# A change to a kernel

A Trainium2 kernel in raw Bass. Each change is traced through the code before it is run; then its result is given, and at the end why.

## The inputs

From the reference program:

~~~python
kernel_name = 'mk_conv_attn_hybrid_d2_conv_nchw256_r4_ddac19'
~~~

The reference program's inputs, by name, type and shape:

~~~text
x: float32 [4, 64, 56, 56]
L0_conv_w1c: float32 [32, 64]
L0_conv_b1c: float32 [32]
L0_conv_w2c: float32 [32, 64]
L0_conv_b2c: float32 [32]
L0_conv_w3c: float32 [64, 64]
L0_conv_b3c: float32 [64]
L0_conv_bn1_g: float32 [32]
L0_conv_bn1_b: float32 [32]
L0_conv_bn1_m: float32 [32]
L0_conv_bn1_v: float32 [32]
L0_conv_cw1: float32 [32, 32]
L0_conv_bn2_g: float32 [32]
L0_conv_bn2_b: float32 [32]
L0_conv_bn2_m: float32 [32]
L0_conv_bn2_v: float32 [32]
L0_conv_cw2: float32 [8, 32]
L0_conv_cw2_b: float32 [8]
L1_attn_att_w: float32 [192]
L1_attn_z_w: float32 [64, 128]
L1_attn_z_b: float32 [64]
L1_attn_r_w: float32 [64, 128]
L1_attn_r_b: float32 [64]
L1_attn_f_w: float32 [64, 128]
L1_attn_f_b: float32 [64]
L1_ffn_Wg: float32 [64, 8]
L1_ffn_bg: float32 [8]
L1_ffn_W1: float32 [8, 64, 256]
L1_ffn_b1: float32 [8, 256]
L1_ffn_W2: float32 [8, 256, 64]
L1_ffn_b2: float32 [8, 64]
~~~

## The kernel

This version passes the check below. Parts that the changes do not touch are left out, as marked.

~~~python
from contextlib import ExitStack
import numpy as np
import concourse.bass as bass
from concourse import mybir
F32 = mybir.dt.float32
F16 = mybir.dt.float16
ALU = mybir.AluOpType
ACT = mybir.ActivationFunctionType
AX = mybir.AxisListType
B, C, H, W = 4, 64, 56, 56
PIX = H * W
PAIRS = B // 2
K, PAD = 7, 3
HP, WP = H + 2 * PAD, W + 2 * PAD
CR = 32
NH, SP = 8, 8
NQ = 4
ROWS = 8
CH = ROWS * W
NCH = H // ROWS
STEPS = 2 * K
WROWS = ROWS + K - 1
WIN = WROWS * WP
PADDED = HP * WP
STAGE = PADDED + 4
BANK = 512
EPS = 1e-5
def taps(j):
    return j // 2, NQ * (j % 2), NQ if j % 2 == 0 else K - NQ
def columns(parts):
    at, out = 0, {}
    for name, n in parts:
        out[name] = (at, at + n)
        at += n
# ... lines 35 to 44 stand in the diff
            return ctx.enter_context(nc.sbuf_tensor(name, shape, dt))
        def sem(name):
            return ctx.enter_context(nc.semaphore(name))
        xin = sb("cp_xin", [128, PAIRS, PIX])
        xn = sb("cp_xn", [128, PAIRS, PIX])
        stats = sb("cp_stats", [128, PAIRS, NCH, 6])
# ... lines 51 to 76 left out
        def vec(name):
            a = CONV_COLS["vec"][0] + VEC[name]
            return cst[:, a:a + 1]
        def mat(name, i=0, n=128):
            a = CONV_COLS[name][0] + i * n
            return cst[:, a:a + n]
        with nc.Block() as block:
            @block.sync
            def _(sp):
                for t in range(PAIRS):
                    src = x[2 * t:2 * t + 2].rearrange("b c h w -> (b c) (h w)")
                    for a, cut in enumerate(CUTS):
                        sp.dma_start(xin[:, t, cut], src[:, cut]).then_inc(x_in[t][a], 16)
# ... lines 90 to 103 left out
            def _(v):
# ... lines 105 to 110 left out
                v.tensor_copy(half[:, 0:1], vec("mhalf"))
                v.tensor_copy(half[:, 1:2], vec("mhalf"))
                v.tensor_scalar(bnv[:, 0:1], vec("v1"), EPS, None, ALU.add)
                v.tensor_scalar(bnv[:, 1:2], vec("v2"), EPS, None, ALU.add).then_inc(var_ready, 1)
                v.wait_ge(rstd_ready, 1)
                link(v.tensor_tensor(tmp[:, 0:1], vec("g1"), bnv[:, 0:1], ALU.mult))
                link(v.tensor_tensor(tmp[:, 1:2], vec("g2"), bnv[:, 1:2], ALU.mult))
                link(v.tensor_tensor(tmp[:, 2:3], vec("b1"), vec("m1"), ALU.subtract))
                link(v.scalar_tensor_tensor(out=tmp[:, 2:3], in0=tmp[:, 2:3], scalar=tmp[:, 0:1],
                                            in1=vec("t1"), op0=ALU.mult, op1=ALU.add))
                link(v.tensor_tensor(tmp[:, 3:4], vec("b2"), tmp[:, 0:1], ALU.mult))
                link(v.tensor_tensor(vec("m2"), vec("m2"), tmp[:, 1:2], ALU.mult))
                link(v.tensor_tensor(vec("t2"), vec("t2"), vec("m2"), ALU.subtract))
                v.tensor_scalar(cwt[:, :], mat("cw1"), tmp[:, 1:2], None, ALU.mult).then_inc(bn_ready, 1)
                v.wait_ge(cw_turned, 1)
                v.tensor_copy(mat("cw1"), psx[:, 1, 0, 0:128]).then_inc(cw_copied, 1)
# ... lines 127 to 140 left out
                v.tensor_scalar(var[:, :], var[:, :], EPS, None, ALU.add).then_inc(var_ready, 1)
                v.wait_ge(rstd_ready, 2)
                for t in range(PAIRS):
                    v.tensor_scalar(xn[:, t, :], xin[:, t, :], gm[:, t, 0:1], rstd[:, t:t + 1],
                                    ALU.subtract, ALU.mult).then_inc(xn_ready, 1)
# ... lines 146 to 160 left out
            def _(act):
# ... lines 162 to 164 left out
                for k in range(NCH):
                    act.wait_ge(conv_done, k + 1)
                    ps = psx[:, k % 2, :, 0:CH]
                    rows = slice(PAD + k * ROWS, PAD + (k + 1) * ROWS)
                    act.activation(x1[:, k * CH:(k + 1) * CH], ps[:, 0, :], ACT.Identity,
                                   bias=tmp[:, 2:3], scale=tmp[:, 0:1]).then_inc(evac_done, 1)
                    act.activation(x2v[:, rows, PAD:PAD + W], ps[:, 1, :].rearrange("p (r c) -> p r c", c=W),
                                   ACT.Identity, bias=tmp[:, 3:4], scale=tmp[:, 0:1]).then_inc(evac_done, 1)
                    for s in range(2):
                        x3v = x3st[:, s, 0:PADDED].rearrange("p (r c) -> p r c", c=WP)
                        act.activation(x3v[:, rows, PAD:PAD + W],
                                       ps[:, 2 + s, :].rearrange("p (r c) -> p r c", c=W), ACT.Identity,
                                       bias=vec("b3b" if s else "b3a")).then_inc(evac_done, 1)
            @block.tensor
            def _(pe):
                pe.wait_ge(c_in, 16)
                pe.wait_ge(bn_ready, 1)
                pe.transpose(psx[:, 1, 0, 0:128], cwt[:, :], mat("ident")).then_inc(cw_turned, 1)
# ... lines 183 to 185 left out
                for k in range(NCH):
# ... lines 187 to 190 left out
                    for o, name, i in ((0, "w1", 0), (1, "w2", 0), (2, "w3", 0), (3, "w3", PAIRS)):
                        for t in range(PAIRS):
                            if k == 0 and o == 0:
                                pe.wait_ge(xn_ready, t + 1)
                            part = slice(64 * t, 64 * t + 64)
                            ins = pe.matmul(psx[part, k % 2, o, 0:CH], mat(name, i + t)[:, part],
                                            xn[:, t, k * CH:(k + 1) * CH], start=True, stop=True,
                                            tile_position=(0, 64 * t))
                    ins.then_inc(conv_done, 1)
def conv_main(nc, x, cst, front, win, x3_dram, x3_sent, conv_out, tres_in, last_in):
    with ExitStack() as ctx:
        def sb(name, shape, dt=F32):
            return ctx.enter_context(nc.sbuf_tensor(name, shape, dt))
        def psum(name, shape):
# ... lines 205 to 227 stand in the diff
        hrelu_done = sem("cm_hrelu_done")
# ... lines 229 to 292 stand in the diff
                            dst = bass.AP(tensor=conv_out.tensor, offset=r * PIX + c * CH,
# ... lines 294 to 542 stand in the diff
GROUP = 4
NG = -(-NT // GROUP)
E, HID = 8, 256
HT = E * HID // 128
EP = E // 2
BACK = 13
NORM = 112
TOK_COLS, TOK_N = columns([
    ("ident", 128), ("drop", 128), ("wx", 3 * 128), ("wa", 3 * C), ("den", 128), ("fold", C), ("tvec", 12)])
# ... lines 552 to 565 left out
def attention(nc, tok, tres, xa, xhat, xT, xs, vh, vl, wa, attn, tres_in, last_in, t1_dram, in_t, rden_dram):
    with ExitStack() as ctx:
        def sb(name, shape, dt=F32):
            return ctx.enter_context(nc.sbuf_tensor(name, shape, dt))
        def psum(name, shape):
            return ctx.enter_context(nc.psum_tensor(name, shape, F32))
        def sem(name):
            return ctx.enter_context(nc.semaphore(name))
# ... lines 574 to 586 left out
        rden = sb("at_rden", [128, CH])
# ... lines 588 to 592 left out
        mhalf = sb("at_mhalf", [128, 2 * NT])
# ... lines 594 to 613 left out
        back = sem("at_back")
# ... lines 615 to 625 left out
        top_done = sem("at_top_done")
# ... lines 627 to 631 left out
        exp_done = sem("at_exp_done")
        sum_done = sem("at_sum_done")
        sums_out = sem("at_sums_out")
        gathered = sem("at_gathered")
# ... lines 636 to 640 left out
        def mat(name, i=0, n=128):
            a = TOK_COLS[name][0] + i * n
            return tok[:, a:a + n]
        def vec(name):
            a = TOK_COLS["tvec"][0] + TVEC[name]
            return tok[:, a:a + 1]
# ... lines 647 to 681 left out
                def denominators(m, k, n):
                    sp.wait_ge(sums_out, n + 1)
                    for a in range(2):
                        sp.dma_start(halves[:, a, :],
                                     attn[64 * a + C - 1:64 * a + C, m, columns_of(k)]
                                     .rearrange("p (a n) -> p a n", n=DN)).then_inc(gathered, 16)
                    sp.wait_ge(inverted, n + 1)
                    sp.dma_start(rden_dram.rearrange("o (a n) -> (o a) n", n=DN), den[:, :]).then_inc(rden_sent, 16)
                    sp.wait_ge(rden_sent, (n + 1) * 16)
                    if not (isinstance(n, int) and n == 0):
                        sp.wait_ge(divided, n)
                    sp.dma_start(rden[:, :], rden_dram.broadcast_to([128, CH])).then_inc(rden_in, 16)
# ... lines 694 to 1008 left out
def gates_and_experts(nc, tok, ffn_c, wa, xhat, xT, attn, tres, in_t, t1_dram, out):
    with ExitStack() as ctx:
        def sb(name, shape, dt=F32):
            return ctx.enter_context(nc.sbuf_tensor(name, shape, dt))
        def sem(name):
            return ctx.enter_context(nc.semaphore(name))
        R = NT * 2
        NHB = 8
# ... lines 1017 to 1027 left out
        mhalf = sb("ge_mhalf", [128, R])
        lg = sb("ge_lg", [128, R, E])
# ... lines 1030 to 1032 left out
        hid = sb("ge_hid", [128, NHB, CH])
        wide = sb("ge_wide", [128, CH])
        part = sb("ge_part", [128, EP, CH])
# ... lines 1036 to 1064 left out
        back = sem("ge_back")
# ... lines 1066 to 1071 left out
        exp_done = sem("ge_exp_done")
# ... lines 1073 to 1079 left out
        wide_done = sem("ge_wide_done")
        wide_out = sem("ge_wide_out")
# ... lines 1082 to 1086 left out
        def mat(name, i=0, n=128):
            cols, tile = (FFN_COLS, ffn) if name in FFN_COLS else (TOK_COLS, tok)
            a = cols[name][0] + i * n
            return tile[:, a:a + n]
        def vec(name):
            a = TOK_COLS["tvec"][0] + TVEC[name]
            return tok[:, a:a + 1]
# ... lines 1094 to 1109 left out
        with nc.Block() as block:
# ... lines 1111 to 1120 left out
                def body(b, k, u, before):
                    sp.wait_ge(res_done, u + 1)
                    i = b % 2
                    sp.dma_start(bass.AP(tensor=out.tensor, offset=b * C * PIX + k * CH, ap=[[PIX, C], [1, CH]]),
                                 tres[64 * i:64 * i + 64, b // 2, columns_of(k)]).then_inc(sent, 16)
# ... lines 1126 to 1162 left out
                def logits(t):
                    pe.wait_ge(back_out, (t + 1) * NG)
                    for n in range(NT):
                        w = tile_tokens(n)
                        ins = pe.matmul(ps_n[0:w, 1, 16 * n:16 * n + 16], xhat[:, t, n * TT:n * TT + w],
                                        mat("wg", 0, 2 * E), start=True, stop=True)
                    ins.then_inc(logits_done, 1)
# ... lines 1170 to 1222 left out
                    def hidden(j):
                        n = order(j // HP2)[j % HP2][0]
                        behind = len(hidden_banks(b))
                        if b == 1 and isinstance(k, int) and j < 4:
                            behind = 2
                        if before or j >= behind:
                            pe.wait_ge(gelu_done, u * HT + j - behind + 1)
                        for h, w in enumerate((w1h, w1l)):
                            ins = pe.matmul(ps[:, hidden_bank(b, j), 0:CH], w[:, n * 128:(n + 1) * 128],
                                            own16[b // 2][:, b % 2, columns_of(k)], start=(h == 0), stop=(h == 1))
                        ins.then_inc(h_done, 1)
# ... lines 1234 to 1339 left out
                def body(b, k, u, before):
                    for j in range(HT):
                        n = order(j // HP2)[j % HP2][0]
                        act.wait_ge(h_done, u * HT + j + 1)
                        if before or j >= NHB:
                            act.wait_ge(o_done, u * EP + j // HP2 - 1)
                        act.activation(hid[:, j % NHB, :], ps[:, hidden_bank(b, j), 0:CH], ACT.Gelu,
                                       bias=mat("b1", n, 1)).then_inc(gelu_done, 1)
                        if b == 0:
                            aside(k, j)
# ... lines 1350 to 1486 left out
                        v.scalar_tensor_tensor(out=part[:, ep, :], in0=ps_o[:, ep % 2, 0:CH], scalar=mat("b2", ep, 1),
                                               in1=wide[:, :], op0=ALU.add,
                                               op1=ALU.mult).then_inc(part_done, 1)
# ... lines 1490 to 1499 left out
            def _(pool):
# ... lines 1501 to 1508 left out
                pool.tensor_tensor(lo[0], xhat[:, 0, :], hi[0], ALU.subtract).then_inc(split, 1)
                def body(b, k, u, before):
                    pool.wait_ge(part_done, u * EP + 2)
                    pool.tensor_tensor(total[:, 0, :], part[:, 0, :], part[:, 1, :], ALU.add).then_inc(sum_done, 1)
                    pool.wait_ge(part_done, u * EP + 3)
                    pool.wait_ge(sum_done, u * 3 + 1)
                    pool.tensor_tensor(total[:, 0, :], total[:, 0, :], part[:, 2, :], ALU.add).then_inc(sum_done, 1)
# ... lines 1516 to 1519 left out
                    pool.tensor_tensor(total[:, 1, :], total[:, 0, :], part[:, 3, :], ALU.add).then_inc(sum_done, 1)
# ... lines 1521 to 1527 left out
    def put(name, a, i=0):
        cols, out = (FFN_COLS, ffn) if name in FFN_COLS else (TOK_COLS, tok)
        at = cols[name][0] + i * a.shape[1]
        out[:a.shape[0], at:at + a.shape[1]] = a
# ... lines 1532 to 1565 left out
    v[:, TVEC["one"]] = np.tile(np.arange(C) == C - 1, 2)
# ... lines 1567 to 1574 left out
def build(nc, x, conv_c, tok_c, ffn_c, out):
    x3_dram = nc.dram_tensor("x3_dram", (B * NH, SP, STAGE), F32).ap()
    conv_out = nc.dram_tensor("conv_out", (B, C, PIX), F32).ap()
    t1_dram = nc.dram_tensor("t1_dram", (PAIRS, 128, PIX), F32).ap()
    rden_dram = nc.dram_tensor("rden_dram", (1, CH), F32).ap()
    with ExitStack() as whole:
        def sb(name, shape):
            return whole.enter_context(nc.sbuf_tensor(name, shape, F32))
        def sems(name, n):
            return [whole.enter_context(nc.semaphore(f"{name}{i}")) for i in range(n)]
        front = sb("front", [128, PIX + PADDED])
        win = sb("win", [128, 2, SP, WIN])
# ... lines 1587 to 1598 left out
        tres = tokens_of_front(front)
# ... lines 1600 to 1607 left out
def conv_constants(w):
    f = np.float32
    out = np.zeros((128, CONV_N), f)
    def put(name, a, i=0):
        at = CONV_COLS[name][0] + i * a.shape[1]
        out[:, at:at + a.shape[1]] = a
    for name, src in (("w1", w["L0_conv_w1c"]), ("w2", w["L0_conv_w2c"])):
# ... lines 1615 to 1620 left out
    for s in range(2):
        for t in range(PAIRS):
# ... lines 1623 to 1625 left out
            put("w3", m.reshape(128, 128), s * PAIRS + t)
    m = np.zeros((B, CR, B, CR), f)
    for b in range(B):
        m[b, :, b, :] = w["L0_conv_cw1"]
    put("cw1", m.reshape(128, 128))
    m = np.zeros((B, CR, B, NH), f)
    for b in range(B):
        m[b, :, b, :] = w["L0_conv_cw2"].T
    put("cw2", m.reshape(128, 32))
# ... lines 1635 to 1641 stand in the diff
            (("b1", "b1c"), ("b2", "b2c"), ("g1", "bn1_g"), ("t1", "bn1_b"), ("m1", "bn1_m"), ("v1", "bn1_v"),
             ("g2", "bn2_g"), ("t2", "bn2_b"), ("m2", "bn2_m"), ("v2", "bn2_v"))}
# ... lines 1644 to 1649 stand in the diff
        v[:, VEC[n]] = a
    put("vec", v)
    return out
def kernel(**inputs):
    import concourse.bacc as bacc
    from concourse.bass_utils import run_bass_kernel_spmd
    w = {n: np.asarray(a) for n, a in inputs.items()}
    tok_c, ffn_c = token_constants(w)
    arrays = {"x": np.ascontiguousarray(w["x"]), "conv_c": conv_constants(w), "tok_c": tok_c, "ffn_c": ffn_c}
# ... lines 1659 to 1664 left out
~~~

## The check

Each version is built for the chip and then run in the instruction-level simulator with its race detector on. The run must end, and the outputs must be finite and agree with the reference within bounds. A version can fail by a data race, a semaphore race, a deadlock, NaN or inf, wrong values, a read of memory that it has not written, or a refusal by the build. The simulator fills memory that was never written with NaN and refuses most reads of bytes that still belong to an earlier tile. The race detector takes semaphore waits and drains, with what follows from them, as order. Queue order serves between TensorE's matmuls and transposes, except in the row-tile case below; on another engine it does not order a compute instruction's write after an earlier compute instruction's read, whatever the distance. It also counts as data races, when nothing orders them, two engines on one PSUM bank and 32-partition quadrant, reads included; two matmuls from different row tiles of one tiling mode into one bank and quadrant; and two Pool instructions in which different Q7 cores both read or both write the same 16 partitions, the cores being counted from each operand's start partition. A wait on an engine's compute instruction covers its earlier compute instructions. Most reads of SBUF or PSUM bytes last written under another tensor's name are refused, padding included.

## Change 1, to the kernel above

~~~diff
--- before.py
+++ after.py
@@ -35,10 +35,11 @@
     return out, at
 CONV_COLS, CONV_N = columns([
     ("w1", PAIRS * 128), ("w2", PAIRS * 128), ("w3", 2 * PAIRS * 128), ("cw1", 128), ("cw2", 32),
-    ("pair_mean", 128), ("tap_sum", 32), ("tap_sum_all", 128), ("ident", 128),
+    ("pair_mean", 128), ("tap_in", 32), ("rot1", 128), ("rot2", 128), ("tap_sum_all", 128),
+    ("ident", 128),
     ("vec", 16)])
 VEC = {n: i for i, n in enumerate(
-    ["b1", "b2", "b3a", "b3b", "g1", "t1", "m1", "v1", "g2", "t2", "m2", "v2", "cw2b", "mhalf"])}
+    ["b1", "b2", "b3a", "b3b", "g1", "t1", "m1", "v1", "g2", "t2", "m2", "v2", "cw2b", "cw2b3", "mhalf"])}
 def conv_prepare(nc, x, consts, tok_c, cst, tok, x1, x2p, x3st, x3_dram, x3_sent):
     with ExitStack() as ctx:
         def sb(name, shape, dt=F32):
@@ -205,23 +206,23 @@
             return ctx.enter_context(nc.psum_tensor(name, shape, F32))
         def sem(name):
             return ctx.enter_context(nc.semaphore(name))
-        diff = sb("cm_diff", [128, 2, NQ, CH])
-        hid = sb("cm_hid", [128, 2, 2, 2, CH])
-        lg = sb("cm_lg", [128, 2, STEPS, CH])
-        prod = sb("cm_prod", [128, 2, NQ, CH])
-        top = sb("cm_top", [128, CH])
+        QCH = CH // NQ
+        EXT = QCH // 2
+        ND, RING = 3, 18
+        diff = sb("cm_diff", [128, ND, NQ, CH])
+        hid = sb("cm_hid", [128, 2, B, CH])
+        lg = sb("cm_lg", [128, RING, CH])
+        prod = sb("cm_prod", [128, 2, NQ, CH + EXT])
+        top = sb("cm_top", [128, 2, CH])
         topb = sb("cm_topb", [128, CH])
-        tq = sb("cm_tq", [32, 3, CH])
-        dsum = sb("cm_dsum", [128, CH])
-        QCH = CH // NQ
-        rden_q = sb("cm_rden_q", [128, QCH])
+        rden_q = sb("cm_rden_q", [128, 2, EXT])
         rden_d = sb("cm_rden_d", [128, NQ, QCH])
         rden = sb("cm_rden", [128, CH])
         cout = sb("cm_cout", [128, 2, CH])
-        ps_hid = psum("cm_ps_hid", [128, 2, 2, BANK])
+        ps_hid = psum("cm_ps_hid", [128, B, BANK])
         ps_lg = psum("cm_ps_lg", [128, BANK])
         ps_acc = psum("cm_ps_acc", [128, 2, BANK])
-        ps_den = psum("cm_ps_den", [128, BANK])
+        ps_ev = psum("cm_ps_ev", [128, BANK])
         sub_done = sem("cm_sub_done")
         relu_done = sem("cm_relu_done")
         hid_done = sem("cm_hid_done")
@@ -229,64 +230,58 @@
         logit_done = sem("cm_logit_done")
         logit_out = sem("cm_logit_out")
         run_done = sem("cm_run_done")
+        rot_done = sem("cm_rot_done")
         top_done = sem("cm_top_done")
         shift_done = sem("cm_shift_done")
-        exp_done = sem("cm_exp_done")
+        ev_done = sem("cm_ev_done")
+        ext_done = sem("cm_ext_done")
         win_in = [sem(f"cm_win_in{a}") for a in range(2)]
         prod_done = sem("cm_prod_done")
         acc_done = sem("cm_acc_done")
         acc_out = sem("cm_acc_out")
-        den_done = sem("cm_den_done")
-        den_out = sem("cm_den_out")
         rden_done = sem("cm_rden_done")
         rden_placed = sem("cm_rden_placed")
         wide_done = sem("cm_wide_done")
         wide_out = sem("cm_wide_out")
         out_done = sem("cm_out_done")
         out_sent = sem("cm_out_sent")
-        out_free = sem("cm_out_free")
         lanes_done = sem("cm_lanes_done")
-        gathered = sem("cm_gathered")
-        topb_done = sem("cm_topb_done")
-        TOPS = 3
-        SHIFT_D, EXP_D, SUM_D = 3, 4, 5
-        DEN_AT = SUM_D + 1
-        HALVES = 2 * STEPS
+        N = NCH * STEPS
+        SHIFT_D, SUM_D = 17, 18
+        LAST = STEPS - 1
+        FIRST_TURN, SECOND_TURN = LAST + 2, LAST + 3
+        OUT_D, WIDE_D, MUL_D = LAST + SUM_D + 1, LAST + SUM_D + 2, LAST + SUM_D + 3
+        TURNS = range(-1, N - STEPS + MUL_D + 1)
         def mat(name, n=128):
             a = CONV_COLS[name][0]
             return cst[:, a:a + n]
         def vec(name):
             a = CONV_COLS["vec"][0] + VEC[name]
             return cst[:, a:a + 1]
-        def schedule(eng, body):
-            body(0, 0, 0)
-            body(1, 1, 1)
-            with eng.Fori(0, (NCH - 3) // 2) as it:
-                body(it * 2 + 2, 0, None)
-                body(it * 2 + 3, 1, None)
-            body(NCH - 1, (NCH - 1) % 2, NCH - 1)
-            body(NCH, NCH % 2, NCH)
-            body(NCH + 1, (NCH + 1) % 2, NCH + 1)
+        def step_at(T, d):
+            return T - d if 0 <= T - d < N else None
+        def chunk_at(T, d):
+            c, k = divmod(T - d, STEPS)
+            return c if k == 0 and 0 <= c < NCH else None
+        def lane_bias(s):
+            return vec("cw2b" if taps(s % STEPS)[2] == NQ else "cw2b3")
         tres, xa = tokens_of_front(front), second_window(win)
-        def stage(i, par, known, j, d):
-            back, k = divmod(j - d, STEPS)
-            if known is not None and not 0 <= known + back < NCH:
-                return None
-            return i + back, (par + back) % 2, k
         with nc.Block() as block:
             @block.sync
             def _(sp):
-                sp.sem_inc(out_free, 1)
+                def fetch(t, cut, arrived):
+                    sp.dma_start(tres[:, t, cut], conv_out[2 * t:2 * t + 2].rearrange("b c n -> (b c) n")[:, cut]) \
+                        .then_inc(arrived, 16)
                 sp.wait_ge(x3_sent, 64)
-                def body(i, par, known):
-                    if known is None or known < NCH:
-                        if known is None or known >= 2:
-                            sp.wait_ge(prod_done, (i - 1) * HALVES)
-                        for q in range(NQ):
-                            src = bass.AP(tensor=x3_dram.tensor, offset=q + i * (ROWS * WP),
-                                          ap=[[SP * STAGE, B * NH], [STAGE, SP], [1, WIN]])
-                            sp.dma_start(win[32 * q:32 * q + 32, par, :, :], src).then_inc(win_in[par], 16)
-                    if known is None or known >= 2:
+                for i in range(NCH + 2):
+                    if i < NCH:
+                        if i >= 2:
+                            sp.wait_ge(prod_done, (i - 1) * 2 * STEPS)
+                        for b in range(B):
+                            src = bass.AP(tensor=x3_dram.tensor, offset=b * NH * SP * STAGE + i * (ROWS * WP),
+                                          ap=[[1, NQ], [SP * STAGE, NH], [STAGE, SP], [1, WIN]])
+                            sp.dma_start(win[32 * b:32 * b + 32, i % 2, :, :], src).then_inc(win_in[i % 2], 16)
+                    if i >= 2:
                         c = i - 2
                         sp.wait_ge(out_done, c + 1)
                         for r in range(4):
@@ -294,249 +289,231 @@
                                           ap=[[C * PIX, B], [SP * PIX, NH], [4 * PIX, 2], [1, CH]])
                             sp.dma_start(dst, cout[32 * r:32 * r + 32, :, :]).then_inc(out_sent, 16)
                         sp.wait_ge(out_sent, (c + 1) * 64)
-                        sp.sem_inc(out_free, 1)
-                    if known == NCH:
-                        sp.wait_ge(sub_done, NCH * STEPS)
-                        sp.wait_ge(prod_done, (NCH - 1) * HALVES)
+                    if i == NCH:
+                        sp.wait_ge(sub_done, N)
+                        sp.wait_ge(hid_done, N)
+                        sp.wait_ge(prod_done, (NCH - 1) * 2 * STEPS)
                         for t in range(PAIRS):
                             fetch(t, slice(0, PIX - CH), tres_in[t])
                             sp.dma_start(xa[:, t, :], x[2 * t:2 * t + 2].rearrange("b c h w -> (b c) (h w)")) \
                                 .then_inc(tres_in[t], 16)
-                def fetch(t, cut, arrived):
-                    sp.dma_start(tres[:, t, cut], conv_out[2 * t:2 * t + 2].rearrange("b c n -> (b c) n")[:, cut]) \
-                        .then_inc(arrived, 16)
-                schedule(sp, body)
                 for t in range(PAIRS):
                     fetch(t, slice(PIX - CH, PIX), last_in[t])
             @block.gpsimd
             def _(pool):
-                pool.memset(rden_d[:, :, :], 0.0).then_inc(lanes_done, 1)
-                pool.wait_ge(lanes_done, 1)
-                for a in range(2):
-                    pool.memset(lg[96:128, a, 1::2, :], 0.0).then_inc(lanes_done, 1)
+                def sub(s):
+                    c, k = divmod(s, STEPS)
+                    dy, x0, n = taps(k)
+                    if s >= ND:
+                        pool.wait_ge(hid_done, s - ND + 1)
+                    a = bass.AP(tensor=front, offset=c * CH, ap=[[PIX + PADDED, 128], [0, n], [1, CH]])
+                    b = bass.AP(tensor=front, offset=c * (ROWS * WP) + PIX + dy * WP + x0,
+                                ap=[[PIX + PADDED, 128], [1, n], [WP, ROWS], [1, W]])
+                    pool.tensor_tensor(diff[:, s % ND, 0:n, :].rearrange("p n (r c) -> p n r c", c=W),
+                                       a.rearrange("p n (r c) -> p n r c", c=W), b, ALU.subtract).then_inc(sub_done, 1)
+                def shift(s):
+                    c, k = divmod(s, STEPS)
+                    if k == 0:
+                        pool.wait_ge(top_done, 2 * c + 2)
+                    pool.tensor_tensor(lg[:, s % RING, :], lg[:, s % RING, :], topb[:, :],
+                                       ALU.subtract).then_inc(shift_done, 1)
+                for T in TURNS:
+                    if step_at(T, -1) is not None:
+                        sub(T + 1)
+                    if step_at(T, SHIFT_D) is not None:
+                        shift(T - SHIFT_D)
             @block.vector
             def _(v):
-                def sub(i, par, j, early):
-                    dy, x0, n = taps(j)
-                    if not early:
-                        v.wait_ge(hid_done, i * HALVES + 2 * (j - 1))
-                    a = bass.AP(tensor=front, offset=i * CH, ap=[[PIX + PADDED, 128], [0, n], [1, CH]])
-                    b = bass.AP(tensor=front, offset=i * (ROWS * WP) + PIX + dy * WP + x0,
-                                ap=[[PIX + PADDED, 128], [1, n], [WP, ROWS], [1, W]])
-                    v.tensor_tensor(diff[:, j % 2, 0:n, :].rearrange("p n (r c) -> p n r c", c=W),
-                                    a.rearrange("p n (r c) -> p n r c", c=W), b, ALU.subtract).then_inc(sub_done, 1)
-                def running(c, par, k):
-                    n = 32 * taps(k)[2]
-                    v.wait_ge(logit_out, c * STEPS + k + 1)
+                def running(s):
+                    c, k = divmod(s, STEPS)
+                    v.wait_ge(logit_out, s + 1)
                     if k == 0:
-                        v.tensor_copy(top[:, :], lg[:, par, k, :]).then_inc(run_done, 1)
+                        if c >= 2:
+                            v.wait_ge(rot_done, 2 * (c - 1))
+                        v.tensor_scalar(top[:, c % 2, :], ps_lg[:, 0:CH], lane_bias(s), None,
+                                        ALU.add).then_inc(run_done, 1)
                     else:
-                        v.wait_ge(run_done, c * STEPS + k)
-                        v.tensor_tensor(top[0:n, :], top[0:n, :], lg[0:n, par, k, :], ALU.max).then_inc(run_done, 1)
-                def across(c):
-                    v.wait_ge(gathered, c + 1)
-                    v.tensor_tensor(tq[:, 0, :], top[0:32, :], tq[:, 0, :], ALU.max).then_inc(top_done, 1)
-                    v.tensor_tensor(tq[:, 1, :], tq[:, 1, :], tq[:, 2, :], ALU.max).then_inc(top_done, 1)
-                    v.wait_ge(top_done, c * TOPS + 2)
-                    v.tensor_tensor(tq[:, 0, :], tq[:, 0, :], tq[:, 1, :], ALU.max).then_inc(top_done, 1)
-                def shift(c, par, k):
-                    n = 32 * taps(k)[2]
-                    if k == 0:
-                        v.wait_ge(topb_done, c + 1)
-                    v.tensor_tensor(lg[0:n, par, k, :], lg[0:n, par, k, :], topb[0:n, :],
-                                    ALU.subtract).then_inc(shift_done, 1)
-                def product(c, par, k, known_c):
+                        v.wait_ge(run_done, s)
+                        v.scalar_tensor_tensor(out=top[:, c % 2, :], in0=ps_lg[:, 0:CH], scalar=lane_bias(s),
+                                               in1=top[:, c % 2, :], op0=ALU.add, op1=ALU.max).then_inc(run_done, 1)
+                def across(c, turn):
+                    v.wait_ge(rot_done, 2 * c + turn + 1)
+                    if turn == 1 and c >= 1:
+                        v.wait_ge(shift_done, c * STEPS)
+                    v.tensor_tensor(topb[:, :] if turn else top[:, c % 2, :], ps_lg[:, 0:CH], top[:, c % 2, :],
+                                    ALU.max).then_inc(top_done, 1)
+                def product(s, hs):
+                    c, k = divmod(s, STEPS)
                     dy, x0, _ = taps(k)
-                    if known_c == 0 and k == 0:
-                        v.wait_ge(lanes_done, 3)
-                    if k == 0:
-                        v.wait_ge(win_in[par], window_count(c, par, known_c))
-                    v.wait_ge(exp_done, c * STEPS + k + 1)
-                    for hs in range(2):
-                        if not (known_c == 0 and k == 0):
-                            v.wait_ge(acc_done, c * HALVES + 2 * k + hs - 1)
-                        wv = win[:, par, 4 * hs:4 * hs + 4, dy * WP:(dy + ROWS) * WP] \
-                            .rearrange("p s (r c) -> p s r c", c=WP)[:, :, :, x0:x0 + W]
-                        ev = lg[:, par, k, :].unsqueeze(1).broadcast_to([128, 4, CH])
-                        v.tensor_tensor(prod[:, hs, :, :].rearrange("p s (r c) -> p s r c", c=W), wv,
-                                        ev.rearrange("p s (r c) -> p s r c", c=W), ALU.mult).then_inc(prod_done, 1)
-                def window_count(c, par, known_c):
-                    return 64 * (c // 2 + 1) if known_c is not None else (c - par) * 32 + 64
-                def output(c):
-                    v.wait_ge(wide_out, c + 1)
-                    v.tensor_tensor(cout[:, :, :], cout[:, :, :], rden[:, :].unsqueeze(1).broadcast_to([128, 2, CH]),
-                                    ALU.mult).then_inc(out_done, 1)
-                def body(i, par, known):
-                    for j in range(STEPS):
-                        at = stage(i, par, known, j, -1)
-                        if at:
-                            sub(*at, early=(known == 0 and at[2] < 2 and j < 2))
-                        at = stage(i, par, known, j, STEPS + SHIFT_D)
-                        if at:
-                            shift(*at)
-                        at = stage(i, par, known, j, 2)
-                        if at:
-                            running(*at)
-                        back = stage(i, par, known, j, STEPS + SUM_D)
-                        if back:
-                            product(*back, known_c=back[0] if known is not None else None)
-                        if at and j == 1:
-                            across(at[0])
-                        if j == DEN_AT + 3 and (known is None or known >= 2):
-                            output(i - 2)
-                        if j == DEN_AT and (known is None or known >= 2):
-                            v.wait_ge(den_out, i - 1)
-                            v.reciprocal(rden_q[:, :], rden_q[:, :]).then_inc(rden_done, 1)
-                sub(0, 0, 0, True)
-                schedule(v, body)
+                    if hs == 0:
+                        if k == 0:
+                            v.wait_ge(win_in[c % 2], 64 * (c // 2 + 1))
+                        v.wait_ge(ev_done, s + 1)
+                    if s >= 1:
+                        v.wait_ge(acc_done, 2 * (s - 1) + hs + 1)
+                    wv = win[:, c % 2, 4 * hs:4 * hs + 4, dy * WP:(dy + ROWS) * WP] \
+                        .rearrange("p s (r c) -> p s r c", c=WP)[:, :, :, x0:x0 + W]
+                    ev = ps_ev[:, 0:CH].unsqueeze(1).broadcast_to([128, 4, CH])
+                    v.tensor_tensor(prod[:, hs, :, 0:CH].rearrange("p s (r c) -> p s r c", c=W),
+                                    ev.rearrange("p s (r c) -> p s r c", c=W), wv, ALU.mult).then_inc(prod_done, 1)
+                v.memset(hid[96:128, 1, :, :], 0.0).then_inc(lanes_done, 1)
+                v.memset(rden_d[:, :, :], 0.0).then_inc(lanes_done, 1)
+                for T in TURNS:
+                    c = chunk_at(T, MUL_D)
+                    if c is not None:
+                        v.wait_ge(wide_out, c + 1)
+                        v.tensor_tensor(cout[:, :, :], cout[:, :, :],
+                                        rden[:, :].unsqueeze(1).broadcast_to([128, 2, CH]),
+                                        ALU.mult).then_inc(out_done, 1)
+                    c = chunk_at(T, WIDE_D)
+                    if c is not None:
+                        v.wait_ge(acc_out, c + 1)
+                        v.reciprocal(rden_q[:, :, :], rden_q[:, :, :]).then_inc(rden_done, 1)
+                    if step_at(T, 2) is not None:
+                        running(T - 2)
+                    if step_at(T, SUM_D) is not None:
+                        product(T - SUM_D, 0)
+                    for turn, d in ((1, SECOND_TURN), (0, FIRST_TURN)):
+                        c = chunk_at(T, d)
+                        if c is not None:
+                            across(c, turn)
+                    if step_at(T, SUM_D) is not None:
+                        product(T - SUM_D, 1)
             @block.scalar
             def _(act):
-                def front(i, par, j):
-                    n = taps(j)[2]
-                    act.wait_ge(sub_done, i * STEPS + j + 1)
-                    act.activation(diff[:, j % 2, 0:n, :], diff[:, j % 2, 0:n, :], ACT.Relu).then_inc(relu_done, 1)
-                def hidden(i, par, j, known):
-                    n = taps(j)[2]
-                    for a in range(2):
-                        m = min(2, n - 2 * a)
-                        act.wait_ge(hid_done, i * HALVES + 2 * j + a + 1)
-                        if not (known == 0 and j < 2):
-                            act.wait_ge(logit_done, i * STEPS + j - 1)
-                        act.activation(hid[:, j % 2, a, 0:m, :], ps_hid[:, a, 0:m, 0:CH], ACT.Relu,
-                                       bias=vec("t2")).then_inc(hrelu_done, 1)
-                def exponent(c, par, k):
-                    n = 32 * taps(k)[2]
-                    act.wait_ge(shift_done, c * STEPS + k + 1)
-                    act.activation(lg[0:n, par, k, :], lg[0:n, par, k, :], ACT.Exp).then_inc(exp_done, 1)
-                def logits(c, par, k, known_c):
-                    n = 32 * taps(k)[2]
-                    act.wait_ge(logit_done, c * STEPS + k + 1)
-                    if known_c is None or known_c >= 2:
-                        act.wait_ge(acc_done, (c - 2) * HALVES + 2 * k + 2)
-                    act.activation(lg[0:n, par, k, :], ps_lg[0:n, 0:CH], ACT.Identity,
-                                   bias=vec("cw2b")[0:n]).then_inc(logit_out, 1)
-                def gather(c):
-                    act.wait_ge(run_done, (c + 1) * STEPS)
-                    for q in range(1, NQ):
-                        ins = act.copy(tq[:, q - 1, :], top[32 * q:32 * q + 32, :])
-                    ins.then_inc(gathered, 1)
-                def scatter(c):
-                    if not (isinstance(c, int) and c == 0):
-                        act.wait_ge(shift_done, c * STEPS)
-                    act.wait_ge(top_done, (c + 1) * TOPS)
+                def front_relu(s):
+                    n = taps(s % STEPS)[2]
+                    act.wait_ge(sub_done, s + 1)
+                    act.activation(diff[:, s % ND, 0:n, :], diff[:, s % ND, 0:n, :], ACT.Relu).then_inc(relu_done, 1)
+                def hidden(s):
+                    n = 32 * taps(s % STEPS)[2]
+                    act.wait_ge(hid_done, s + 1)
+                    if s >= 2:
+                        act.wait_ge(logit_done, s - 1)
+                    act.activation(hid[0:n, s % 2, :, :], ps_hid[0:n, :, 0:CH], ACT.Relu,
+                                   bias=vec("t2")[0:n]).then_inc(hrelu_done, 1)
+                def logits(s):
+                    act.wait_ge(logit_done, s + 1)
+                    act.activation(lg[:, s % RING, :], ps_lg[:, 0:CH], ACT.Identity,
+                                   bias=lane_bias(s)).then_inc(logit_out, 1)
+                def exp_wide(s):
+                    act.wait_ge(shift_done, s + 1)
+                    if s >= 1:
+                        act.wait_ge(prod_done, 2 * s)
+                    act.activation(ps_ev[:, 0:CH], lg[:, s % RING, :], ACT.Exp).then_inc(ev_done, 1)
+                def exp_ext(s):
+                    if s >= 1:
+                        act.wait_ge(acc_done, 2 * s)
+                    act.activation(prod[:, :, :, CH:CH + EXT],
+                                   lg[:, s % RING, :].rearrange("p (r h n) -> p h r n", h=2, n=EXT),
+                                   ACT.Exp).then_inc(ext_done, 1)
+                def sums_out(c):
+                    act.wait_ge(acc_done, (c + 1) * 2 * STEPS)
+                    if c >= 1:
+                        act.wait_ge(out_sent, c * 64)
+                    act.copy(rden_q[:, :, :], ps_acc[:, :, CH:CH + EXT])
+                    act.copy(cout[:, :, :], ps_acc[:, :, 0:CH]).then_inc(acc_out, 1)
+                def place(c):
+                    act.wait_ge(rden_done, c + 1)
+                    if c == 0:
+                        act.wait_ge(lanes_done, 2)
+                    else:
+                        act.wait_ge(wide_done, c)
                     for q in range(NQ):
-                        ins = act.copy(topb[32 * q:32 * q + 32, :], tq[:, 0, :])
-                    ins.then_inc(topb_done, 1)
-                def body(i, par, known):
-                    for j in range(STEPS):
-                        at = stage(i, par, known, j, -1)
-                        if at:
-                            front(*at)
-                        at = stage(i, par, known, j, 0)
-                        if at:
-                            hidden(*at, known)
-                        at = stage(i, par, known, j, 3)
-                        if at and j == 2:
-                            scatter(at[0])
-                        if j == DEN_AT and (known is None or known >= 2):
-                            act.wait_ge(den_done, i - 1)
-                            act.copy(rden_q[:, :], ps_lg[:, 0:QCH]).then_inc(den_out, 1)
-                        if j == DEN_AT + 1 and (known is None or known >= 2):
-                            act.wait_ge(rden_done, i - 1)
-                            if known == 2:
-                                act.wait_ge(lanes_done, 1)
-                            for q in range(NQ):
-                                part = slice(32 * q, 32 * q + 32)
-                                ins = act.copy(rden_d[part, q, :], rden_q[part, :])
-                            ins.then_inc(rden_placed, 1)
-                        if j == DEN_AT + 2 and (known is None or known >= 2):
-                            act.wait_ge(wide_done, i - 1)
-                            act.copy(rden[:, :], ps_lg[:, 0:CH]).then_inc(wide_out, 1)
-                        at = stage(i, par, known, j, STEPS + EXP_D)
-                        if at:
-                            exponent(*at)
-                        at = stage(i, par, known, j, 1)
-                        if at:
-                            logits(*at, known_c=at[0] if known is not None else None)
-                        at = stage(i, par, known, j, 2)
-                        if at and j == 1:
-                            gather(at[0])
-                        if j == SUM_D - 1 and (known is None or known >= 2):
-                            act.wait_ge(acc_done, (i - 1) * HALVES)
-                            act.wait_ge(out_free, i - 1)
-                            act.copy(dsum[:, :], ps_den[:, 0:CH])
-                            act.copy(cout[:, :, :], ps_acc[:, :, 0:CH]).then_inc(acc_out, 1)
-                front(0, 0, 0)
-                schedule(act, body)
+                        part = slice(32 * q, 32 * q + 32)
+                        ins = act.copy(rden_d[part, q, :], rden_q[part, :, :].rearrange("p h n -> p (h n)"))
+                    ins.then_inc(rden_placed, 1)
+                def widened(c):
+                    act.wait_ge(wide_done, c + 1)
+                    if c >= 1:
+                        act.wait_ge(out_done, c)
+                    act.copy(rden[:, :], ps_lg[:, 0:CH]).then_inc(wide_out, 1)
+                for T in TURNS:
+                    if step_at(T, SUM_D) is not None:
+                        exp_wide(T - SUM_D)
+                    if step_at(T, -1) is not None:
+                        front_relu(T + 1)
+                    c = chunk_at(T, WIDE_D)
+                    if c is not None:
+                        place(c)
+                    if step_at(T, SUM_D) is not None:
+                        exp_ext(T - SUM_D)
+                    if step_at(T, 0) is not None:
+                        hidden(T)
+                    if c is not None:
+                        widened(c)
+                    c = chunk_at(T, OUT_D)
+                    if c is not None:
+                        sums_out(c)
+                    if step_at(T, 1) is not None:
+                        logits(T - 1)
             @block.tensor
             def _(pe):
-                def hidden(i, par, j, known):
-                    n = taps(j)[2]
-                    pe.wait_ge(relu_done, i * STEPS + j + 1)
-                    for a in range(2):
-                        m = min(2, n - 2 * a)
-                        if not (known == 0 and j == 0):
-                            pe.wait_ge(hrelu_done, i * HALVES + 2 * j + a - 1)
-                        for b in range(m):
-                            ins = pe.matmul(ps_hid[:, a, b, 0:CH], mat("cw1"), diff[:, j % 2, 2 * a + b, :],
-                                            start=True, stop=True)
-                        ins.then_inc(hid_done, 1)
-                def denominators(c):
-                    pe.wait_ge(acc_out, c + 1)
-                    for q in range(NQ):
-                        ins = pe.matmul(ps_lg[32 * q:32 * q + 32, 0:QCH], mat("tap_sum", 32),
-                                        dsum[:, q * QCH:(q + 1) * QCH], start=True, stop=True,
-                                        tile_position=(0, 32 * q))
-                    ins.then_inc(den_done, 1)
-                    pe.wait_ge(den_out, c + 1)
-                def widened(c):
+                def hidden(s):
+                    n = taps(s % STEPS)[2]
+                    if s >= 1:
+                        pe.wait_ge(hrelu_done, s)
+                    pe.wait_ge(relu_done, s + 1)
+                    for q in range(n):
+                        for b in range(B):
+                            rows = slice(32 * b, 32 * b + 32)
+                            ins = pe.matmul(ps_hid[32 * q:32 * q + 32, b, 0:CH], mat("cw1")[rows, 32 * b:32 * b + 32],
+                                            diff[rows, s % ND, q, :], start=True, stop=True,
+                                            tile_position=(32 * b, 32 * q))
+                    ins.then_inc(hid_done, 1)
+                def logits(s):
+                    c, k = divmod(s, STEPS)
+                    pe.wait_ge(hrelu_done, s + 1)
+                    if s >= 1:
+                        pe.wait_ge(run_done, s)
+                    if k < 2 and c >= 1:
+                        pe.wait_ge(top_done, 2 * (c - 1) + k + 1)
+                    if s == 1:
+                        pe.wait_ge(lanes_done, 1)
+                    for b in range(B):
+                        ins = pe.matmul(ps_lg[32 * b:32 * b + 32, 0:CH], mat("cw2", 32), hid[:, s % 2, b, :],
+                                        start=True, stop=True, tile_position=(0, 32 * b))
+                    ins.then_inc(logit_done, 1)
+                def rotate(c, turn):
+                    pe.wait_ge(run_done, min(N, (c + 1) * STEPS + turn))
+                    if turn == 1:
+                        pe.wait_ge(top_done, 2 * c + 1)
+                    pe.matmul(ps_lg[:, 0:CH], mat("rot1" if turn else "rot2"), top[:, c % 2, :], start=True,
+                              stop=True).then_inc(rot_done, 1)
+                def widen(c, T):
+                    pe.wait_ge(run_done, min(N, T - 1))
                     pe.wait_ge(rden_placed, c + 1)
                     pe.matmul(ps_lg[:, 0:CH], mat("tap_sum_all"), rden_d[:, :, :].rearrange("p q n -> p (q n)"),
                               start=True, stop=True).then_inc(wide_done, 1)
                     pe.wait_ge(wide_out, c + 1)
-                def logits(c, k):
-                    n = taps(k)[2]
-                    for q in range(n):
-                        if q % 2 == 0:
-                            pe.wait_ge(hrelu_done, c * HALVES + 2 * k + q // 2 + 1)
-                        ins = pe.matmul(ps_lg[32 * q:32 * q + 32, 0:CH], mat("cw2", 32), hid[:, k % 2, q // 2, q % 2, :],
-                                        start=True, stop=True, tile_position=(0, 32 * q))
-                    ins.then_inc(logit_done, 1)
-                def sums(c, par, k, known_c):
-                    if k == 0 and known_c == 0:
-                        pe.wait_ge(lanes_done, 3)
-                    if k == 0 and known_c != 0:
-                        pe.wait_ge(acc_out, c)
-                    r = k % NQ
-                    pe.wait_ge(exp_done, c * STEPS + k + 1)
-                    pe.matmul(ps_den[32 * r:32 * r + 32, 0:CH], mat("tap_sum", 32), lg[:, par, k, :],
-                              start=(k < NQ), stop=(k >= STEPS - NQ), tile_position=(0, 32 * r))
-                    for hs in range(2):
-                        pe.wait_ge(prod_done, c * HALVES + 2 * k + hs + 1)
-                        for r in range(4):
-                            ins = pe.matmul(ps_acc[32 * r:32 * r + 32, hs, 0:CH], mat("tap_sum", 32),
-                                            prod[:, hs, r, :], start=(k == 0), stop=(k == STEPS - 1),
-                                            tile_position=(0, 32 * r))
-                        ins.then_inc(acc_done, 1)
-                def body(i, par, known):
-                    for j in range(STEPS):
-                        at = stage(i, par, known, j, 0)
-                        if at:
-                            hidden(*at, known)
-                        at = stage(i, par, known, j, 1)
-                        if at and not (at[2] == 0 and isinstance(at[0], int) and at[0] == 0):
-                            pe.wait_ge(logit_out, at[0] * STEPS + at[2])
-                        if known is None or known >= 2:
-                            if j == DEN_AT:
-                                denominators(i - 2)
-                            if j == DEN_AT + 2:
-                                widened(i - 2)
-                        if at:
-                            logits(at[0], at[2])
-                        at = stage(i, par, known, j, STEPS + SUM_D)
-                        if at:
-                            sums(*at, known_c=at[0] if known is not None else None)
-                schedule(pe, body)
+                def sums(s, hs):
+                    c, k = divmod(s, STEPS)
+                    if hs == 0:
+                        if k == 0 and c >= 1:
+                            pe.wait_ge(acc_out, c)
+                        pe.wait_ge(ext_done, s + 1)
+                    pe.wait_ge(prod_done, 2 * s + hs + 1)
+                    for r in range(4):
+                        ins = pe.matmul(ps_acc[32 * r:32 * r + 32, hs, 0:CH + EXT], mat("tap_in", 32),
+                                        prod[:, hs, r, :], start=(k == 0), stop=(k == STEPS - 1),
+                                        tile_position=(0, 32 * r))
+                    ins.then_inc(acc_done, 1)
+                for T in TURNS:
+                    if step_at(T, 0) is not None:
+                        hidden(T)
+                    if step_at(T, SUM_D + 1) is not None:
+                        sums(T - SUM_D - 1, 1)
+                    for turn, d in ((1, SECOND_TURN), (0, FIRST_TURN)):
+                        c = chunk_at(T, d)
+                        if c is not None:
+                            rotate(c, turn)
+                    c = chunk_at(T, WIDE_D)
+                    if c is not None:
+                        widen(c, T)
+                    if step_at(T, 1) is not None:
+                        logits(T - 1)
+                    if step_at(T, SUM_D) is not None:
+                        sums(T - SUM_D, 0)
 TT = 128
 NT = -(-PIX // TT)
 LAST = PIX - (NT - 1) * TT
@@ -1635,7 +1612,10 @@
     eye = np.eye(128, dtype=f)
     put("ident", eye)
     put("pair_mean", np.kron(np.eye(64, dtype=f), np.full((2, 2), 0.5, f)))
-    put("tap_sum", np.tile(np.eye(32, dtype=f), (4, 1)))
+    lanes = [(b, q, h) for b in range(B) for q in range(NQ) for h in range(NH)]
+    put("tap_in", np.array([[float(p == (b, p[1], h)) for b in range(B) for h in range(NH)] for p in lanes], f))
+    for turn in (1, 2):
+        put(f"rot{turn}", np.array([[float(p == (b, (q + turn) % NQ, h)) for b, q, h in lanes] for p in lanes], f))
     put("tap_sum_all", np.tile(np.eye(32, dtype=f), (4, 4)))
     b3 = w["L0_conv_b3c"].reshape(NH, 2, 4)
     rows = {n: np.tile(w["L0_conv_" + s], B) for n, s in
@@ -1644,6 +1624,7 @@
     for s, n in enumerate(("b3a", "b3b")):
         rows[n] = np.broadcast_to(b3[:, s].T, (B, 4, NH)).reshape(128)
     rows["cw2b"] = np.tile(w["L0_conv_cw2_b"], 16)
+    rows["cw2b3"] = np.where(np.array([q for b, q, h in lanes]) < NQ - 1, rows["cw2b"], f(-1.0e30))
     rows["mhalf"] = np.full(128, -0.5, f)
     v = np.zeros((128, 16), f)
     for n, a in rows.items():
~~~

### Trace

1. Hunks in order.
- Constants: `tap_sum` goes; `tap_in` (32), `rot1`, `rot2` (128 each) and vec row `cw2b3` arrive. VEC has 15 names in 16 columns.
- `conv_main` buffers: `diff` 3 deep, `hid` [128,2,B,CH], `lg` an 18-slot ring, `prod` widened by EXT=56, `top` 2 deep, `rden_q` [128,2,56]. PSUM: `ps_hid` 4 banks, `ps_lg` 1, `ps_acc` 2, `ps_ev` 1, which makes 8.
- Semaphores: `rot_done`, `ev_done`, `ext_done` added; `exp_done`, `den_*`, `out_free`, `gathered`, `topb_done` removed.
- All five engine programs are unrolled over T from -1. Subtract and shift move to Pool.
- `conv_constants` fills the new matrices and `cw2b3`.

2. Sizes. CH=448, QCH=112, EXT=56, N=7*14=98. WIDE_D=13+18+2=33, OUT_D=32, MUL_D=34, FIRST_TURN=15, SECOND_TURN=16. TURNS runs -1..118; the last chunk has T-34=84, so T=118 is included. A `prod` row is 448+56=504 fp32, within the 512 of one bank. SBUF: old diff 14336 + hid 14336 + lg 50176 + prod 14336 + top, topb 3584 + tq 5376 + dsum 1792 + rden_q 448 + rden_d, rden 3584 + cout 3584 = 111552 bytes. New: diff 21504 + hid 14336 + lg 32256 + prod 16128 + top 3584 + topb 1792 + rden_q 448 + 3584 + cout 3584 = 97216. It shrinks by 14336; the constants grow by (32+256-32)*4 = 1024. Space closes.

3. Layout. The window DMA now fills partition 32b+8q+h: source dims [1,NQ],[SP*STAGE,NH],[STAGE,SP],[1,WIN], destination 32 partitions by SP by WIN, equal counts. Each chunk adds 4*16=64 to `win_in[i%2]`, and the wait `64*(c//2+1)` matches. Refill for i waits `prod_done >= (i-1)*28`, all products of chunk i-2. Largest read offset: q=3 of the last slot reaches 3+6*8*62+14*62-1 = 3846, under STAGE=62*62+4=3848. The last four elements are the padding of x3st; its writer in `conv_prepare` is unprinted but the old q=3 source read the same bytes.

4. Hidden matmuls: `mat("cw1")[rows, 32*b:32*b+32]`, K=32 at row 32b, output at partition 32q, bank b. cw1 is block diagonal over b and `tensor_copy` puts its transposed form there, so block b serves. Row tiles differ by b but each b has its own bank, so no two row tiles share a bank: `ps_hid[32q.., b]`. Column tiles within one bank share a row tile. Good. Start flag per quadrant clears only that quadrant.

5. Logits: `hid[:, s % 2, b, :]` with q lanes on partitions against `mat("cw2", 32)`. cw2 is kron over 4 blocks: row (i,CR), column (i,NH). Output 32b+8q+h. Does hid 96:128 exist for odd taps? For n=3, slot is s%2=1 since STEPS is even; `v.memset(hid[96:128, 1, :, :], 0.0)` fills it, and PE waits `lanes_done >= 1` at s==1. Even slot is fully written. The lane q=3 then gets `cw2b3` = -1e30 in odd steps. Bias for h: cw2b tiled by 8, matching. -1e30 minus top remains finite, Exp gives 0. The product with win at q=3 reads x0+3..: `x0:x0+W` with x0=4, plus q=3 shift: columns up to 63 of width 62, crossing to the next row, finite; at the end of the window WIN=14*62 the slice stops at 4+56=60 and the shift lies in DRAM. Finite times 0 is 0.

6. `ps_lg` sharing. Logits s written by PE at T=s+1; read by ACT `logits` (waits logit_done) and DVE `running` (waits `logit_out >= s+1`). So ACT then DVE, ordered. PE's next write waits `run_done >= s + 1`, which follows logit_out. Rotations: chunk c FIRST at T=14c+15, SECOND at 14c+16. At T=14c+15, PE does rotate(c,0) before logits(14c+14), that is k=0 of chunk c+1. rotate(c,0) waits run_done >= 14(c+1): all steps of c. Then logits k=0, c+1 waits `top_done >= 2c+1`, after across(c,0). At 14c+16 rotate(c,1) waits run_done >= 14(c+1)+1 and top_done 2c+1, then logits k=1 waits top_done 2c+2. For the last chunk min(N, 99)=98. Every write follows the earlier read.

7. DVE order for that: at T=14c+16, DVE runs running(14c+14), then product hs 0, across(c,1) then across(c,0). With FIRST_TURN 15: at T=14c+15 DVE runs running(14c+13), then across(c,0) waits rot_done 2c+1. PE at the same T waits run_done 14c+14: given. At T=14c+16, running(14c+14) needs logits k=0, issued by PE at T=14c+15 after across(c,0). Then across(c,1). `top[:, c%2]` is written by across(c,0), read by rotate(c,1) and across(c,1). Read-after-write on DVE: across(c,1) waits rot_done 2c+2, whose matmul waited top_done 2c+1. For across(c,0), the prior running on top is covered by rot_done 2c+1, which waited run_done. running at k=0 for c>=2 overwrites top[c%2], read by rotate(c-2,1) and by across(c-2,1): `rot_done >= 2(c-1)` covers the PE read. The DVE read by across(c-2,1) needs an order too, as queue order does not order write after read; it is top_done 2(c-1), waited by PE in logits(k=1) of chunk c-1, whose logit_out DVE waited on later. Closed transitively.

8. Rotation maths. rot2: p→ column q with p.q=(q+2)%4, `lhsT.T @ rhs` gives lane q the value of lane q+2; max; then rot1 covers all four. Is it exact and finite? Values near -1e30 only in lanes whose max over even steps is normal; `top` after 14 steps is normal. fine. Matmul of zeros with finite values stays finite.

9. topb: across(c,1) waits `shift_done >= c*14` for the old readers. Pool shift k==0 waits top_done 2c+2. shift(s) at T=s+17, first s=14c: 14c+17, after DVE's T=14c+16. It reads `lg[:, s % 18]` written by ACT logits at T=s+1; top_done 2c+2 implies all logit_out of chunk c. Good, all steps. Pool in-place: same partitions, same cores per instruction.

10. lg ring: ACT `logits(s)` overwrites slot of s-18, at T=s+1. That slot's readers: exp_wide(s-18) and exp_ext(s-18) at T=s, on ACT itself, and Pool shift. ACT write after its own earlier read needs a wait. logits(s) waits logit_done s+1. Does that cover exp_wide(s-18) and exp_ext(s-18), issued at T=s on ACT? ACT `hidden(s)` at T=s is issued after both, PE `logits(s)` waits `hrelu_done >= s+1`, and a wait on an engine's compute instruction covers its earlier compute instructions. The 18-slot ring closes with nothing to spare.

11. Pool `diff`: sub(s) waits `hid_done >= s-2`, so step s-3, the slot's last user, has been read; ACT's in-place Relu precedes that matmul. All Pool operands are SBUF and start at partition 0. The Trainium skill's GPSIMD page bars PSUM for Pool; neither `sub` nor `shift` touches it.

12. `ps_ev`: exp_wide(s) waits `prod_done >= 2s`, both reads of s-1; product hs=0 waits `ev_done`. Each DVE instruction has one PSUM tensor input (`ev`, or `ps_lg`), as the skill's PSUM page requires. The fp32 writes are legal.

13. `prod`: the main part waits `acc_done >= 2(s-1)+hs+1`, the extension waits 2s; sums waits `ext_done` and `prod_done`. `ps_acc`: sums_out waits 28(c+1), and the next start waits `acc_out >= c` before both banks. The extension puts element 112r+56hs+n in quadrant r, and `place` copies it to `rden_d[32r.., r, 56hs+n]`, so `tap_sum_all` widens the right column. `tap_in` sums q within (b,h), and `cout[32r+8b+h, hs]` matches the output pattern's channel 8h+4hs+r.

14. Tails. `rden_q`: ACT writes, DVE inverts after `acc_out`, ACT places after `rden_done`. sums_out(c+1) rewrites it after place(c): `rden_placed` is waited by widen before later `acc_done`. `rden` waits `out_done >= c`; `cout` waits `out_sent >= 64c`; `rden_d` waits `wide_done >= c`, or `lanes_done >= 2` first. widen's `ps_lg` write waits run_done T-1, every logits so far; the last rotations (T=99,100) precede the reciprocal at T=103, which `rden_placed` carries.

15. Could it deadlock? Take T=33. ACT: exp_wide(15) needs products of T=32; front_relu(34) needs Pool sub(34), which needs hidden(31); place(0) needs the reciprocal, first on DVE this turn after `acc_out` from T=32; exp_ext(15) needs PE sums(14,1), issued before widen; hidden(33) needs PE's first item. PE widen needs running(31), logit_out 32 from T=32. Then `wide_out` comes from widened, whose predecessors all precede widen on PE. At T=32 sums(14,0) waits `acc_out >= 1`, and ACT's sums_out(0) needs only sums(13,1), earlier on PE. The waits all point backwards. SP at i=c+2 blocks on out_done (T=14c+34), yet chunk c+3's window is needed at T=14c+60. No cycle.

16. Final fetch: `sub_done >= 98` frees `front`, and prod_done 168 frees slot 1 (chunk 5); chunk 6 uses slot 0. Chunk 5's output has been waited for. The window DMA's four source dims against three destination dims have the same form as the retained output DMA, whose destination splits 32 partitions into B by NH.

17. Nothing printed fails. The riskiest access is the ACT rewrite of `lg[:, s % RING, :]` right behind exp_ext(s-18); `pe.wait_ge(hrelu_done, s + 1)` followed by `act.wait_ge(logit_done, s + 1)` closes it. Remaining doubt lies in unprinted uses of `tap_sum` and the builder's handling of the 32x32 tiles. The forecast is a pass.

Verdict before the run: it passes the check (chance of passing: 83 in 100).

### Result

The version passed the check. It also gave the right result on a Trainium2 chip.

## Why change 1 passed

A near version failed with a data race:

~~~text
RaceCondition: Serialization hazard (Pool instruction with Q7 core 6 writing SBUF partitions 96-111 then Pool instruction with Q7 core 0 writing SBUF partitions 96-111): the earlier instruction is Pool instruction #8 and engine Pool is only synchronized with Pool instructions through #7 when the current instruction issues; two Q7 cores both reading, or both writing, the same 16 SBUF partitions at the same time can corrupt data and hang the Pool engine (seen on trn2 hardware). Make the Pool engine wait for the earlier instruction's completion before it issues the current one.
Earlier instruction:
[cut]
~~~

From that version to this one:

~~~diff
--- before.py
+++ after.py
@@ -321,7 +321,4 @@
                     if step_at(T, -1) is not None:
                         sub(T + 1)
-                    if T == -1:
-                        pool.memset(hid[96:128, 1, :, :], 0.0).then_inc(lanes_done, 1)
-                        pool.memset(rden_d[:, :, :], 0.0).then_inc(lanes_done, 1)
                     if step_at(T, SHIFT_D) is not None:
                         shift(T - SHIFT_D)
@@ -360,4 +357,6 @@
                     v.tensor_tensor(prod[:, hs, :, 0:CH].rearrange("p s (r c) -> p s r c", c=W),
                                     ev.rearrange("p s (r c) -> p s r c", c=W), wv, ALU.mult).then_inc(prod_done, 1)
+                v.memset(hid[96:128, 1, :, :], 0.0).then_inc(lanes_done, 1)
+                v.memset(rden_d[:, :, :], 0.0).then_inc(lanes_done, 1)
                 for T in TURNS:
                     c = chunk_at(T, MUL_D)
~~~

The easiest place to break is the zeroing of `hid[96:128, 1, :, :]`. The change moves `sub` and `shift` to Pool, and their operands all start at partition 0: `diff[:, s % ND, 0:n, :]`, the `front` patterns, `lg[:, s % RING, :]`, `topb[:, :]`. Core 6 therefore always owns partitions 96-111.

The near version issued `pool.memset(hid[96:128, 1, :, :], 0.0)` right after `sub(T + 1)` at T = -1. Cores are counted from the operand's start, so core 0 writes 96-111 there. The message reports core 6, then core 0, with no wait for instruction #8. The pair is likely `sub(0)` and that memset, although the two write different tensors. The full `rden_d` memset behind it would likely be the reverse pair; not run.

Here `v.memset(hid[96:128, 1, :, :], 0.0).then_inc(lanes_done, 1)` runs on the Vector engine, and `pe.wait_ge(lanes_done, 1)` at s == 1 orders the reader.

The deciding rule comes from the message and the check's text; the Trainium skill's GPSIMD page adds that consecutive Pool instructions are no barrier between cores. The kernel before the change also had Pool memsets at 96, of `lg`; there `pool.wait_ge(lanes_done, 1)` separated them from the full `rden_d` memset.

The trace in hindsight. The forecast was right. Steps 9 ("same partitions, same cores") and 11 ("start at partition 0") hold the deciding facts, but step 11 ties them only to PSUM access and step 17 ranks the `lg` ring as riskiest.

Step 1, "All five engine programs are unrolled over T from -1": four are; sync runs `for i in range(NCH + 2)`.

Step 5, "columns up to 63": the highest is 4+3+55 = 62.

Step 7, "across(c,1) then across(c,0)" at T=14c+16: only across(c,1) runs on that turn; across(c,0) ran at T=14c+15, as the step's later sentences say.

Step 12, "Each DVE instruction has one PSUM tensor input": the `cout` multiply and the reciprocal have none.

Steps 3 and 17 lean on left-out lines, the writer of `x3st` and other uses of `tap_sum`; the pass settles these and the 32x32 tiles for the check, and the chip run gave the right result.

To carry over. When a change puts full-partition work on Pool, compare the start partitions of neighbouring Pool instructions there, even on different tensors: a start at 96 beside a start at 0, where both read or both write the same 16 partitions, needs a completion wait or an explicit drain between them, or another engine.
